# A change to a kernel

A Trainium2 kernel in Tile for eight cores. Each change is traced through the code before it is run; then its result is given, and at the end why.

## The inputs

From the reference program:

~~~python
kernel_name = 'mk_conv_preact_d2_conv_nchw512_r2_31fa46'
~~~

The reference program's inputs, by name, type and shape, before any split over the cores:

~~~text
x: bfloat16 [8, 256, 32, 32]
L0_conv_w_sta: bfloat16 [128, 256, 1, 1]
L0_conv_b_sta: bfloat16 [128]
L0_conv_w_cv1: bfloat16 [256, 512, 1, 1]
L0_conv_b_cv1: bfloat16 [256]
L0_conv_w_cv2: bfloat16 [256, 512, 1, 1]
L0_conv_b_cv2: bfloat16 [256]
L0_conv_w_cvend: bfloat16 [256, 512, 1, 1]
L0_conv_b_cvend: bfloat16 [256]
L0_conv_w_dwh: bfloat16 [512, 1, 1, 3]
L0_conv_b_dwh: bfloat16 [512]
L0_conv_w_dwv: bfloat16 [512, 1, 3, 1]
L0_conv_b_dwv: bfloat16 [512]
L0_conv_w_ddwh: bfloat16 [512, 1, 1, 3]
L0_conv_b_ddwh: bfloat16 [512]
L0_conv_w_ddwv: bfloat16 [512, 1, 3, 1]
L0_conv_b_ddwv: bfloat16 [512]
L0_conv_w_c1: bfloat16 [512, 512, 1, 1]
L0_conv_b_c1: bfloat16 [512]
L1_conv_w1: bfloat16 [256, 256]
L1_conv_w2: bfloat16 [256, 256]
~~~

## The kernel

This version passes the check below.

~~~python
import numpy as np
import ml_dtypes
import concourse.bass as bass
import concourse.tile as tile
from concourse import mybir
ALL = ("core_a", "core_b", "hbm")
BF = mybir.dt.bfloat16
F32 = mybir.dt.float32
ACTF = mybir.ActivationFunctionType
OP = mybir.AluOpType
AX = mybir.AxisListType
def input_shard_spec():
    return {"x": (ALL, None, None, None)}
def _consts():
    ident = np.eye(128, dtype=np.float32)
    bandw = np.zeros((128, 8, 32), np.float32)
    for s in range(128):
        r, c = divmod(s, 32)
        for j in range(8):
            for co in range(32):
                if abs(r + 2 - j) <= 2 and abs(c - co) <= 2:
                    bandw[s, j, co] = 1.0
    i64 = np.tile(np.eye(64, dtype=np.float32), (2, 1))
    cb = np.concatenate([ident, 225.0 * ident, bandw.reshape(128, 256), i64], axis=1)
    g = np.kron(np.eye(16, dtype=np.float32), np.full((8, 8), 0.125, np.float32))
    cf = np.concatenate([g, ident], axis=1)
    return cb.astype(ml_dtypes.bfloat16), cf.astype(np.float32)
def kernel(tc, ins, outs):
    nc = tc.nc
    out = outs[0]
    cb_np, cf_np = _consts()
    cb_d = nc.inline_tensor(cb_np, name="cst_b")
    cf_d = nc.inline_tensor(cf_np, name="cst_f")
    LN_EPS = float(np.log(1e-6))
    with (
        tc.sbuf_pool(name="sb", bufs=1) as sb,
        tc.sbuf_pool(name="wk", bufs=3) as wk,
        tc.sbuf_pool(name="wl", bufs=1) as wl,
    ):
        pre0 = nc.scalar.preload_act_table_set("silu_and_others")
        xb = sb.tile([128, 2, 1024], BF, name="xb")
        xv = ins["x"][0].rearrange("(t p) h w -> t p (h w)", p=128)
        cf = sb.tile([128, 256], F32, name="cf")
        cb = sb.tile([128, 576], BF, name="cb")
        def load_w(name, ot, kk, eng):
            t = wl.tile([128, ot, kk], BF, name="w_" + name)
            s_ = ins[name]
            s_ = s_[:, :, 0, 0] if len(s_.shape) == 4 else s_[:, :]
            eng.dma_start(out=t[:], in_=s_.rearrange("(t p) k -> p t k", p=128))
            return t
        bnames = ["sta", "cv1", "cv2", "cvend", "dwv", "ddwv", "c1"]
        bn = [1, 2, 2, 2, 4, 4, 4]
        NB = sum(bn)
        brow = sb.tile([NB, 128], BF, name="brow")
        boff = {}
        o = 0
        for n, k in zip(bnames, bn):
            boff[n] = o
            o += k
        def load_b(n, k, eng):
            eng.dma_start(
                out=brow[boff[n] : boff[n] + k, :], in_=ins["L0_conv_b_" + n][:].rearrange("(t p) -> t p", p=128)
            )
        nc.sync.dma_start(out=xb[:, 0, :], in_=xv[0])
        nc.scalar.dma_start(out=xb[:, 1, :], in_=xv[1])
        nc.gpsimd.dma_start(out=cf[:], in_=cf_d[:, :])
        wn_sta = load_w("L0_conv_w_sta", 1, 256, nc.sync)
        nc.scalar.dma_start(out=cb[:], in_=cb_d[:, :])
        gmat, identf = cf[:, 0:128], cf[:, 128:256]
        ident, ident225 = cb[:, 0:128], cb[:, 128:256]
        bandw = cb[:, 256:512]
        i64 = cb[:, 512:576]
        bsta = sb.tile([1, 128], BF, name="bsta")
        nc.sync.dma_start(out=bsta[:], in_=ins["L0_conv_b_sta"][:].unsqueeze(0))
        wn_cv1 = load_w("L0_conv_w_cv1", 2, 512, nc.sync)
        wn_cv2 = load_w("L0_conv_w_cv2", 2, 512, nc.sync)
        wn_c1 = load_w("L0_conv_w_c1", 4, 512, nc.sync)
        wn_ce = load_w("L0_conv_w_cvend", 2, 512, nc.sync)
        wn_2 = load_w("L1_conv_w2", 2, 256, nc.sync)
        wn_1 = load_w("L1_conv_w1", 2, 256, nc.sync)
        half = sb.tile([128, 4], F32, name="half")
        nc.gpsimd.memset(half[:], -0.5)
        ones = sb.tile([1, 128], F32, name="ones")
        nc.gpsimd.memset(ones[:], 1.0)
        oneb = sb.tile([1, 2], BF, name="oneb")
        nc.gpsimd.memset(oneb[:], 0.0)
        nc.gpsimd.memset(oneb[:, 0:1], 1.0)
        NEG = -3.0e38
        y1p = []
        for k in range(4):
            t = sb.tile([128, 36, 32], BF, name=f"y1p{k}")
            if k < 3:
                nc.gpsimd.memset(t[:, 0:2, :], NEG)
                nc.gpsimd.memset(t[:, 34:36, :], NEG)
            y1p.append(t)
        hbuf = sb.tile([128, 32, 36], BF, name="hbuf")
        nc.gpsimd.memset(hbuf[:, :, 0:2], NEG)
        nc.gpsimd.memset(hbuf[:, :, 34:36], NEG)
        dwH = sb.tile([128, 2, 4, 3], BF, name="dwH")
        dwV = sb.tile([128, 2, 4, 2, 3], BF, name="dwV")
        for i, n in enumerate(["dwh", "ddwh"]):
            nc.sync.dma_start(
                out=dwH[:, i, :, :], in_=ins["L0_conv_w_" + n][:].rearrange("(t p) a b c -> p t (a b c)", p=128)
            )
        for i, n in enumerate(["dwv", "ddwv"]):
            for hf in range(2):
                nc.sync.dma_start(
                    out=dwV[64 * hf : 64 * hf + 64, i, :, :, :].rearrange("p t j k -> p (t j) k"),
                    in_=ins["L0_conv_w_" + n][:].rearrange("(t p) a b c -> p t (a b c)", p=64),
                )
        for n, k in zip(bnames, bn):
            load_b(n, k, nc.sync)
        brow2 = sb.tile([16, 2, 64], BF, name="brow2")
        for i, n in enumerate(["dwh", "ddwh"]):
            for dp in range(2):
                nc.sync.dma_start(
                    out=brow2[8 * i : 8 * i + 8, dp, :], in_=ins["L0_conv_b_" + n][:].rearrange("(t p) -> t p", p=64)
                )
        EPE, EPL, EACT, EDVE = (
            mybir.EngineType.PE, mybir.EngineType.Pool, mybir.EngineType.Activation, mybir.EngineType.DVE
        )
        ENG = {EPE, EPL, EACT, EDVE}
        groups = [list(range(8))]
        recv = sb.tile([128, 8, 4, 512], BF, name="recv")
        cwrap = sb.tile([1, 3, 8, 16], F32, name="cevery")
        vC = [None] * 4
        x2 = sb.tile([128, 2, 1024], BF, name="x2")
        f = sb.tile([128, 2, 1024], BF, name="f")
        with tc.collective(replica_groups=groups, shared_outs=[recv[:], cwrap[:]], sems=7) as cc:
            with tc.manual_schedule(engines=ENG), tc.psum_pool(name="pa", bufs=1) as pa:
                def bank(name, dt=F32):
                    return pa.tile([128, 512 if dt == F32 else 1024], dt, name=name, tag="bk", bufs=8)
                def transpose_w(wn, wt, ot, blks, eng):
                    flat = wt[:].rearrange("p k o -> p (k o)")
                    pt = bank("wtp", BF)
                    b0 = blks[0]
                    for j, bl in enumerate(blks):
                        k, oo = divmod(bl, ot)
                        nc.tensor.transpose(pt[:, j * 128 : (j + 1) * 128], wn[:, oo, k * 128 : (k + 1) * 128], ident)
                    n = len(blks) * 128
                    def evac(eng):
                        eng_copy = nc.scalar.copy if eng == "act" else nc.vector.tensor_copy
                        eng_copy(flat[:, b0 * 128 : b0 * 128 + n], pt[:, 0:n])
                    if eng is None:
                        return evac
                    evac(eng)
                def wtile(name, ot, kt):
                    return sb.tile([128, kt, ot * 128], BF, name=name)
                wt_sta, wt_cv1, wt_cv2 = wtile("wt_sta", 1, 2), wtile("wt_cv1", 2, 4), wtile("wt_cv2", 2, 4)
                wt_c1, wt_ce, wt_2 = wtile("wt_c1", 4, 4), wtile("wt_ce", 2, 4), wtile("wt_2", 2, 2)
                R8 = list(range(8))
                mv = sb.tile([128, 2, 2], F32, name="mva")
                sta = [sb.tile([128, 2, 6], F32, name=f"sta{t}") for t in range(2)]
                def aggr1(t):
                    nc.vector.bn_aggr(mv[:, t, :], sta[t][:])
                def ex2(t):
                    nc.vector.scalar_tensor_tensor(
                        mv[:, t, 1:2], mv[:, t, 0:1], mv[:, t, 0:1], mv[:, t, 1:2], OP.mult, OP.add
                    )
                def bn1(t, h):
                    nc.vector.bn_stats(sta[t][:, h, :], xb[:, t, h * 512 : (h + 1) * 512])
                bn1(0, 0)
                bn1(0, 1)
                bn1(1, 0)
                aggr1(0)
                bn1(1, 1)
                ex2(0)
                aggr1(1)
                ex2(1)
                transpose_w(wn_sta, wt_sta, 1, [0, 1], "act")
                transpose_w(wn_cv1, wt_cv1, 2, R8, "act")
                gpt = bank("gpt")
                gp = gpt[:, 0:4]
                nc.tensor.matmul(gp, gmat, mv[:].rearrange("p a b -> p (a b)"), start=True, stop=True)
                g = sb.tile([128, 2, 2], F32, name="ga")
                nc.vector.tensor_copy(g[:].rearrange("p a b -> p (a b)"), gp)
                msq = sb.tile([128, 2], F32, name="msq")
                nc.vector.tensor_mul(msq[:], g[:, :, 0], g[:, :, 0])
                var = sb.tile([128, 2], F32, name="vara")
                nc.vector.scalar_tensor_tensor(var[:], g[:, :, 1], 1e-5, msq[:], OP.add, OP.subtract)
                rstd = sb.tile([128, 2], F32, name="rstda")
                nc.gpsimd.tensor_tensor(rstd[:], var[:], half[:, 0:2], OP.pow)
                transpose_w(wn_cv2, wt_cv2, 2, R8, "act")
                ws = sb.tile([128, 2, 128], BF, name="ws")
                for t in range(2):
                    nc.vector.tensor_scalar(ws[:, t, :], wt_sta[:, t, :], rstd[:, t : t + 1], None, OP.mult)
                nmr = sb.tile([128, 2], F32, name="nmra")
                nc.vector.scalar_tensor_tensor(nmr[:], g[:, :, 0], -1.0, rstd[:], OP.mult, OP.mult)
                nmh = sb.tile([128, 2, 2], BF, name="nmh")
                nc.vector.tensor_copy(nmh[:, :, 0], nmr[:])
                nc.vector.tensor_sub(nmh[:, :, 1], nmr[:], nmh[:, :, 0])
                zp0, zp1, bpt = bank("zp0"), bank("zp1"), bank("bpt")
                bp2 = bpt[:, 0:2]
                bst = sb.tile([128, 1], F32, name="bst")
                for n, zp in enumerate((zp0, zp1)):
                    for t in range(2):
                        nc.tensor.matmul(
                            zp[:], ws[:, t, :], xb[:, t, n * 512 : (n + 1) * 512], start=(t == 0), stop=(t == 1)
                        )
                    if n == 0:
                        nc.tensor.matmul(bp2, bsta[:], oneb[:], start=True, stop=False)
                        for t in range(2):
                            nc.tensor.matmul(bp2, wt_sta[:, t, :], nmh[:, t, :], start=False, stop=(t == 1))
                        nc.vector.tensor_reduce(bst[:], bp2, AX.X, OP.add)
                pm0 = sb.tile([128, 2], F32, name="pm0")
                for n, zp in enumerate((zp0, zp1)):
                    nc.scalar.activation(
                        y1p[0][:, 2 + 16 * n : 18 + 16 * n, :], zp[:].rearrange("p (h w) -> p h w", w=32),
                        ACTF.Silu, bias=bst[:],
                    )
                    nc.vector.tensor_reduce(pm0[:, n : n + 1], y1p[0][:, 2 + 16 * n : 18 + 16 * n, :], AX.XY, OP.max)
                pre1 = nc.scalar.preload_act_table_set("natural_log_exp_and_others")
                negr = sb.tile([128, 1], F32, name="negr")
                nege = sb.tile([128, 1], F32, name="nege")
                rcap = sb.tile([1, 1], F32, name="rcap")
                bankA = bank("bankA", BF)
                bankB = bank("bankB", BF)
                vS = bankA[:].rearrange("p (t c) -> p t c", c=128)
                yT = bankB[:, 0:512].rearrange("p (t c) -> p t c", c=128)
                smr = bankB[0:1, 512:768].bitcast(F32)
                smc = bankB[:, 768:1024].bitcast(F32)
                def exchange(pm, k):
                    nc.tensor.transpose(smr, pm, identf)
                    c = sb.tile([1, 1], F32, name=f"c{k}")
                    nc.vector.tensor_reduce(c[:], smr, AX.X, OP.max)
                    mine = sb.tile([1, 16], F32, name=f"mine{k}")
                    nc.vector.tensor_copy(mine[:], c[:].to_broadcast([1, 16]))
                    inc = cc.remote_dma_broadcast_einops(
                        cwrap[:, k], mine[:], remote_sem=cc.sems[k], repeat="R p f -> S p R f"
                    )
                    cc.wait_inc(cc.sems[k], inc, acquire=[cwrap[:, k]])
                    return c
                def eps_max(k):
                    cg = sb.tile([1, 1], F32, name=f"cg{k}")
                    junk = sb.tile([1, 8], F32, name=f"junk{k}")
                    nc.vector.tensor_scalar(
                        junk[:], cwrap[:, k, :, 0], rcap[:], NEG, OP.min, OP.max, accum_out=cg[:]
                    )
                    return cg
                def eps_rest(k, cg):
                    nc.tensor.matmul(smc[:, 1 + k : 2 + k], ones[:], cg[:], start=True, stop=True)
                    e = sb.tile([128, 1], F32, name=f"eg{k}")
                    nc.scalar.activation(e[:], smc[:, 1 + k : 2 + k], ACTF.Exp, bias=nege[:])
                    return e
                def y1rows(k, t):
                    return y1p[k][:, 2 + 4 * t : 6 + 4 * t, :].rearrange("p a b -> p (a b)")
                def band_mm(dst, lhs, t, b, started):
                    lo, hi = max(0, 4 * t - 2, 16 * b), min(32, 4 * t + 6, 16 * b + 16)
                    if lo >= hi:
                        return
                    off = (lo - (4 * t - 2)) * 32
                    nn = (hi - lo) * 32
                    nc.tensor.matmul(
                        dst[:, lo * 32 - 512 * b : lo * 32 - 512 * b + nn], lhs, bandw[:, off : off + nn],
                        start=not started[b], stop=False, skip_group_check=True,
                    )
                    started[b] = True
                dgH = sb.tile([128, 2, 4, 3, 64], BF, name="dgH")
                dgV = sb.tile([128, 2, 4, 2, 3, 64], BF, name="dgV")
                def build_diag(i):
                    nc.gpsimd.tensor_tensor(
                        dgH[:, i].rearrange("p t k c -> p (t k) c"),
                        i64.unsqueeze(1).to_broadcast([128, 12, 64]),
                        dwH[:, i].rearrange("p t k -> p (t k)").unsqueeze(2).to_broadcast([128, 12, 64]),
                        OP.mult,
                    )
                    for tt in range(2):
                        nc.gpsimd.tensor_tensor(
                            dgV[:, i, 2 * tt : 2 * tt + 2].rearrange("p t j k c -> p (t j k) c"),
                            i64.unsqueeze(1).to_broadcast([128, 12, 64]),
                            dwV[:, i, 2 * tt : 2 * tt + 2].rearrange("p t j k -> p (t j k)").unsqueeze(2).to_broadcast([128, 12, 64]),
                            OP.mult,
                        )
                xs = sb.tile([128, 8, 128], BF, name="ys0")
                for t in range(8):
                    nc.tensor.transpose(vS[:, t, :], y1rows(0, t), ident)
                nc.vector.tensor_max(pm0[:, 0:1], pm0[:, 0:1], pm0[:, 1:2])
                nc.vector.tensor_copy(xs[:, 0:4, :], vS[:, 0:4, :])
                c = exchange(pm0[:, 0:1], 0)
                nc.tensor.matmul(smc[:, 0:1], ones[:], c[:], start=True, stop=True)
                c1a = transpose_w(wn_c1, wt_c1, 4, R8, None)
                nc.vector.tensor_scalar(negr[:], smc[:, 0:1], -1.0, None, OP.mult)
                nc.vector.tensor_scalar(nege[:], smc[:, 0:1], -1.0, LN_EPS, OP.mult, OP.add)
                nc.vector.tensor_scalar(rcap[:], c[:], 55.0, None, OP.add)
                nc.vector.tensor_copy(xs[:, 4:8, :], vS[:, 4:8, :])
                build_diag(0)
                n2 = wk.tile([128, 34, 32], BF, name="n2", tag="n2", bufs=1)
                n4 = wk.tile([128, 32, 32], BF, name="n4", tag="n4", bufs=1)
                m2 = wk.tile([128, 32, 34], BF, name="m2", tag="m2", bufs=1)
                m4 = wk.tile([128, 32, 32], BF, name="m4", tag="m4", bufs=1)
                m5 = wk.tile([128, 32, 32], BF, name="m5", tag="m5", bufs=1)
                def y1max(k):
                    src = y1p[k]
                    return [
                        lambda: nc.vector.tensor_max(n2[:], src[:, 0:34, :], src[:, 1:35, :]),
                        lambda: nc.vector.tensor_max(n4[:], n2[:, 0:32, :], n2[:, 2:34, :]),
                        lambda: nc.vector.tensor_max(hbuf[:, :, 2:34], n4[:], src[:, 4:36, :]),
                        lambda: nc.vector.tensor_max(m2[:], hbuf[:, :, 0:34], hbuf[:, :, 1:35]),
                        lambda: nc.vector.tensor_max(m4[:], m2[:, :, 0:32], m2[:, :, 2:34]),
                        lambda: nc.vector.tensor_max(m5[:], m4[:], hbuf[:, :, 4:36]),
                    ]
                def y1sum(y1s, sp_):
                    for b in range(2):
                        st_ = [False, False]
                        for t in range(8):
                            band_mm(sp_[b], y1s[:, t, :], t, b, st_)
                def y1fin(k, sp_):
                    for b in range(2):
                        nc.tensor.matmul(
                            sp_[b][:], ident225, m5[:].rearrange("p a b -> p (a b)")[:, b * 512 : (b + 1) * 512],
                            start=False, stop=True, skip_group_check=True,
                        )
                def y1evac(k, sp_):
                    for b in range(2):
                        nc.scalar.activation(
                            y1p[k][:, 2 + 16 * b : 18 + 16 * b, :], sp_[b][:].rearrange("p (h w) -> p h w", w=32),
                            ACTF.Copy, scale=0.004,
                        )
                bias = sb.tile([128, NB], F32, name="bias")
                bias2 = sb.tile([128, 16], F32, name="bias2")
                y1s = xs
                vs = [xs[:, 0:4, :], xs[:, 4:8, :]]
                sp_ = None
                zc = {}
                def cv_mm(ct, ks, ns=(0, 1)):
                    wt = wt_cv1 if ct < 2 else wt_cv2
                    oo = ct % 2
                    for k in ks:
                        for n in ns:
                            if ct < 2 or k == 0:
                                r = y1p[k][:, 2 + 16 * n : 18 + 16 * n, :]
                            else:
                                r = vC[k][:, 512 * n : 512 * n + 512]
                            nc.tensor.matmul(
                                zc[ct][n][:], wt[:, k, oo * 128 : (oo + 1) * 128], r, start=(k == 0), stop=(k == 3),
                                skip_group_check=True,
                            )
                def yt_half(k, b, y1n):
                    for t in range(4):
                        nc.tensor.transpose(yT[:, t, :], y1rows(k, 4 * b + t), ident)
                for k in range(3):
                    eb = wk.tile([128, 8, 128], BF, name=f"e{k}", tag="eb", bufs=2)
                    ev = wk.tile([128, 8, 128], BF, name=f"ev{k}", tag="evb", bufs=2)
                    mx = y1max(k)
                    for h in range(2):
                        nc.scalar.activation(eb[:, 4 * h : 4 * h + 4, :], vs[h], ACTF.Exp, bias=negr[:])
                    if k == 0:
                        mx[0]()
                        c1a("act")
                    else:
                        y1fin(k, sp_)
                        y1evac(k, sp_)
                    for h in range(2):
                        nc.vector.tensor_mul(ev[:, 4 * h : 4 * h + 4, :], eb[:, 4 * h : 4 * h + 4, :], vs[h])
                        if k > 0 and h == 0:
                            exch_c()
                    den, num = [bank("d0"), bank("d1")], [bank("n0"), bank("n1")]
                    sd, sn = [False, False], [False, False]
                    y1n = None
                    if k > 0:
                        y1n = sb.tile([128, 8, 128], BF, name=f"y1s{k}")
                    for t in range(4):
                        band_mm(den[0], eb[:, t, :], t, 0, sd)
                    for t in range(4):
                        band_mm(num[0], ev[:, t, :], t, 0, sn)
                    band_mm(den[0], eb[:, 4, :], 4, 0, sd)
                    if k > 0:
                        yt_half(k, 0, y1n)
                        nc.scalar.copy(y1n[:, 0:4, :], yT[:])
                    for t in range(3, 8):
                        band_mm(den[1], eb[:, t, :], t, 1, sd)
                    band_mm(num[0], ev[:, 4, :], 4, 0, sn)
                    if k > 0:
                        mx[0]()
                    mx[1]()
                    cg = eps_max(k)
                    if k == 0:
                        ep = eps_rest(k, cg)
                    for t in range(3, 8):
                        band_mm(num[1], ev[:, t, :], t, 1, sn)
                    if k > 0:
                        ep = eps_rest(k, cg)
                        yt_half(k, 1, y1n)
                        nc.scalar.copy(y1n[:, 4:8, :], yT[:])
                        y1s = y1n
                    mx[2]()
                    mx[3]()
                    sp_ = [bank("sp0"), bank("sp1")]
                    y1sum(y1s, sp_)
                    mx[4]()
                    vn = sb.tile([128, 1024], BF, name=f"vC{k+1}")
                    vC[k + 1] = vn
                    lnd = wk.tile([128, 2, 512], F32, name=f"ln{k}", tag="lnd", bufs=1)
                    pmk = sb.tile([128, 2], F32, name=f"pmk{k+1}")
                    for h in range(2):
                        nc.scalar.activation(lnd[:, h, :], den[h][:], ACTF.Ln, bias=ep[:])
                        nc.scalar.activation(lnd[:, h, :], lnd[:, h, :], ACTF.Exp, scale=-1.0)
                    if k == 2:
                        mx[5]()
                        y1fin(3, sp_)
                        for b in range(2):
                            nc.vector.tensor_scalar(
                                y1p[3][:, 2 + 16 * b : 18 + 16 * b, :], sp_[b][:].rearrange("p (h w) -> p h w", w=32),
                                0.004, None, OP.mult,
                            )
                        zc[0] = [bank("z00"), bank("z01")]
                        cv_mm(0, [0, 1, 2, 3])
                        zc[1] = [bank("z10"), bank("z11")]
                        cv_mm(1, [0, 1, 2, 3])
                    for h in range(2):
                        vh = vn[:, 512 * h : 512 * h + 512]
                        if k < 2:
                            init = NEG if h == 0 else pmk[:, 0:1]
                            nc.vector.tensor_tensor_reduce(
                                vh, num[h][:], lnd[:, h, :], 1.0, init, OP.mult, OP.max, pmk[:, h : h + 1]
                            )
                            for t in range(4):
                                nc.tensor.transpose(vS[:, 4 * h + t, :], vh[:, t * 128 : (t + 1) * 128], ident)
                            if h == 0:
                                mx[5]()
                        else:
                            nc.vector.tensor_mul(vh, num[h][:], lnd[:, h, :])
                    vs = [vS[:, 0:4, :], vS[:, 4:8, :]]
                    if k < 2:
                        def exch_c(pmk=pmk, k=k):
                            exchange(pmk[:, 1:2], k + 1)
                            if k == 0:
                                build_diag(1)
                nc.scalar.preload_act_table_set("silu_and_others")
                ycat = [sb.tile([128, 32, 32], BF, name=f"y{ct}") for ct in range(4)]
                def cv_evac(ct):
                    bo = (boff["cv1"] if ct < 2 else boff["cv2"]) + ct % 2
                    for n in range(2):
                        nc.scalar.activation(
                            ycat[ct][:].rearrange("p a b -> p (a b)")[:, 512 * n : 512 * n + 512], zc[ct][n][:],
                            ACTF.Silu, bias=bias[:, bo : bo + 1],
                        )
                zc[2] = [bank("z20"), bank("z21")]
                cv_mm(2, [0, 1, 2])
                bps = bank("bps", BF)
                nc.tensor.transpose(bps[:, 0:NB], brow[:], ident[0:NB, 0:NB])
                nc.tensor.transpose(bps[:, 32:48], brow2[:].rearrange("a b c -> a (b c)"), ident[0:16, 0:16])
                nc.vector.tensor_copy(bias[:], bps[:, 0:NB])
                nc.vector.tensor_copy(bias2[:], bps[:, 32:48])
                zc[3] = [bank("z30"), bank("z31")]
                cv_mm(3, [0, 1, 2])
                cv_mm(2, [3])
                cv_mm(3, [3])
                for ct in (0, 1, 2, 3):
                    cv_evac(ct)
                transpose_w(wn_c1, wt_c1, 4, list(range(8, 16)), "dve")
                transpose_w(wn_ce, wt_ce, 2, R8, "dve")
                transpose_w(wn_2, wt_2, 2, [0, 1, 2, 3], "dve")
                cur = list(ycat)
                for i in range(4):
                    cv = i // 2
                    dil = 1 + cv
                    for ct in range(4):
                        z = [bank("zd0"), bank("zd1")]
                        if i % 2 == 0:
                            for tap in (1, 0, 2):
                                s = (tap - 1) * dil
                                for j in range(2):
                                    c0, c1 = max(16 * j, -s), min(16 * j + 16, 32 - s)
                                    for b in range(2):
                                        ps_ = slice(64 * b, 64 * b + 64)
                                        nc.tensor.matmul(
                                            z[b][64 * j : 64 * j + 64, :].rearrange("p (h w) -> p h w", w=16)[
                                                :, :, c0 - 16 * j : c1 - 16 * j
                                            ],
                                            dgH[ps_, cv, ct, tap, :], cur[ct][ps_, :, c0 + s : c1 + s],
                                            start=(tap == 1), stop=(tap == 2), skip_group_check=True,
                                        )
                            d = wk.tile([128, 2, 32, 16], BF, name=f"dh{ct}_{i}", tag="dh", bufs=4)
                            df = d[:].rearrange("p b h w -> p b (h w)")
                            bo = 8 * cv + 2 * ct
                            nc.scalar.activation(df[:, 0, :], z[0][:], ACTF.Identity, bias=bias2[:, bo : bo + 1])
                            nc.vector.tensor_scalar(df[:, 1, :], z[1][:], bias2[:, bo + 1 : bo + 2], None, OP.add)
                        else:
                            for tap in (1, 0, 2):
                                s = (tap - 1) * dil
                                r0, r1 = max(0, -s), min(32, 32 - s)
                                for j in range(2):
                                    for b in range(2):
                                        ps_ = slice(64 * b, 64 * b + 64)
                                        nc.tensor.matmul(
                                            z[b][64 * j : 64 * j + 64, :].rearrange("p (h w) -> p h w", w=16)[:, r0:r1, :],
                                            dgV[ps_, cv, ct, j, tap, :], cur[ct][ps_, j, r0 + s : r1 + s, :],
                                            start=(tap == 1), stop=(tap == 2), skip_group_check=True,
                                        )
                            if i == 3:
                                d = sb.tile([128, 32, 32], BF, name=f"dv{ct}_{i}")
                            else:
                                d = wk.tile([128, 32, 32], BF, name=f"dv{ct}_{i}", tag="dv", bufs=4)
                            bo = boff["dwv" if i == 1 else "ddwv"] + ct
                            o_ap = d[:].rearrange("p h (b w) -> p b h w", b=2)
                            nc.scalar.activation(
                                o_ap[:, 0], z[0][:].rearrange("p (h w) -> p h w", w=16), ACTF.Identity,
                                bias=bias[:, bo : bo + 1],
                            )
                            nc.vector.tensor_scalar(
                                o_ap[:, 1], z[1][:].rearrange("p (h w) -> p h w", w=16), bias[:, bo : bo + 1], None, OP.add
                            )
                        cur[ct] = d
                yac = []
                for oo in range(4):
                    z = [bank("zu0"), bank("zu1")]
                    ya = sb.tile([128, 1024], BF, name=f"ya{oo}")
                    for n in range(2):
                        for k in range(4):
                            nc.tensor.matmul(
                                z[n][:], wt_c1[:, k, oo * 128 : (oo + 1) * 128],
                                cur[k][:, 16 * n : 16 * n + 16, :], start=(k == 0), stop=(k == 3),
                            )
                        nc.vector.scalar_tensor_tensor(
                            ya[:, 512 * n : 512 * n + 512], z[n][:], bias[:, boff["c1"] + oo : boff["c1"] + oo + 1],
                            ycat[oo][:, 16 * n : 16 * n + 16, :].rearrange("p a b -> p (a b)"), OP.add, OP.mult,
                        )
                    yac.append(ya)
                bst2 = [sb.tile([128, 2, 6], F32, name=f"stb{oo}") for oo in range(2)]
                def ce_mm(z, oo, n, ks):
                    for k in ks:
                        nc.tensor.matmul(
                            z[:], wt_ce[:, k, oo * 128 : (oo + 1) * 128], yac[k][:, n * 512 : (n + 1) * 512],
                            start=(k == 0), stop=(k == 3), skip_group_check=True,
                        )
                l0 = sb.tile([128, 2, 1024], BF, name="l0")
                def ce_silu(z, oo, n):
                    hs = slice(n * 512, n * 512 + 512)
                    nc.scalar.activation(
                        l0[:, oo, hs], z[:], ACTF.Silu, bias=bias[:, boff["cvend"] + oo : boff["cvend"] + oo + 1]
                    )
                def ce_add(oo, n):
                    hs = slice(n * 512, n * 512 + 512)
                    nc.vector.tensor_add(x2[:, oo, hs], l0[:, oo, hs], xb[:, oo, hs])
                def ce_bn(oo, n):
                    hs = slice(n * 512, n * 512 + 512)
                    nc.vector.bn_stats(bst2[oo][:, n, :], x2[:, oo, hs])
                gst = {}
                def gn_a1(oo):
                    mv = sb.tile([128, 2], F32, name=f"mvb{oo}")
                    nc.vector.bn_aggr(mv[:], bst2[oo][:])
                    gst[oo] = [mv]
                def gn_a2(oo):
                    mv = gst[oo][0]
                    nc.vector.scalar_tensor_tensor(mv[:, 1:2], mv[:, 0:1], mv[:, 0:1], mv[:, 1:2], OP.mult, OP.add)
                def gn_mm(oo):
                    gp = bank("gpb")[:, 0:2]
                    nc.tensor.matmul(gp, gmat, gst[oo][0][:], start=True, stop=True)
                    gst[oo] = gp
                def gn_b1(oo):
                    g = sb.tile([128, 2], F32, name=f"gb{oo}")
                    nc.vector.tensor_copy(g[:], gst[oo])
                    gst[oo] = g
                def gn_b2(oo):
                    g = gst[oo]
                    nv = sb.tile([128, 1], F32, name=f"nvb{oo}")
                    nc.vector.scalar_tensor_tensor(nv[:], g[:, 0:1], g[:, 0:1], g[:, 1:2], OP.mult, OP.subtract)
                    gst[oo] = (g, nv)
                def gn_b3(oo):
                    g, nv = gst[oo]
                    var = sb.tile([128, 1], F32, name=f"varb{oo}")
                    nc.vector.tensor_scalar(var[:], nv[:], -1.0, 1e-5, OP.mult, OP.add)
                    rs_ = sb.tile([128, 1], F32, name=f"rstdb{oo}")
                    nc.gpsimd.tensor_tensor(rs_[:], var[:], half[:, 0:1], OP.pow)
                    nm_ = sb.tile([128, 1], F32, name=f"nmrb{oo}")
                    gst[oo] = (g, rs_, nm_)
                def gn_c(oo):
                    g, rs_, nm_ = gst[oo]
                    nc.vector.scalar_tensor_tensor(nm_[:], g[:, 0:1], -1.0, rs_[:], OP.mult, OP.mult)
                    for h in range(2):
                        hs = slice(h * 512, h * 512 + 512)
                        nc.vector.tensor_scalar(f[:, oo, hs], x2[:, oo, hs], rs_[:], nm_[:], OP.mult, OP.add)
                z0 = [bank("ze00"), bank("ze01")]
                ce_mm(z0[0], 0, 0, [0, 1, 2])
                ce_mm(z0[1], 0, 1, [0, 1, 2])
                ce_mm(z0[0], 0, 0, [3])
                ce_mm(z0[1], 0, 1, [3])
                z1 = [bank("ze10"), bank("ze11")]
                ce_mm(z1[0], 1, 0, [0, 1, 2, 3])
                ce_mm(z1[1], 1, 1, [0, 1, 2, 3])
                ce_silu(z0[0], 0, 0)
                ce_silu(z0[1], 0, 1)
                ce_silu(z1[0], 1, 0)
                ce_silu(z1[1], 1, 1)
                nc.scalar.preload_act_table_set("exp_and_others")
                ce_add(0, 0)
                ce_bn(0, 0)
                ce_add(0, 1)
                ce_add(1, 0)
                ce_bn(0, 1)
                ce_bn(1, 0)
                gn_a1(0)
                ce_add(1, 1)
                gn_a2(0)
                ce_bn(1, 1)
                gn_mm(0)
                gn_b1(0)
                gn_a1(1)
                gn_b2(0)
                gn_a2(1)
                gn_b3(0)
                gn_mm(1)
                gn_b1(1)
                gn_b2(1)
                gn_b3(1)
                gn_c(0)
                gn_c(1)
            with tc.manual_schedule(engines=ENG), tc.psum_pool(name="pt", bufs=2) as pt_:
                def s_t():
                    return pt_.tile([128, 1024], F32, name="s_t", tag="s")
                def t_t():
                    return pt_.tile([128, 4, 128], F32, name="t_t", tag="t")
                def z_t():
                    return pt_.tile([128, 2, 256], F32, name="z_t", tag="z")
                kp = sb.tile([128, 2, 1024], BF, name="kp")
                zk = [s_t(), s_t()]
                for dt_ in range(2):
                    for n in range(2):
                        for ct in range(2):
                            nc.tensor.matmul(
                                zk[ct][:, n * 512 : (n + 1) * 512], wn_1[:, dt_, ct * 128 : (ct + 1) * 128],
                                f[:, dt_, n * 512 : (n + 1) * 512], start=(dt_ == 0), stop=(dt_ == 1), skip_group_check=True,
                            )
                for n in range(2):
                    hs = slice(n * 512, n * 512 + 512)
                    nc.scalar.activation(kp[:, 0, hs], zk[0][:, hs], ACTF.Copy, scale=0.0625)
                    nc.vector.tensor_scalar(kp[:, 1, hs], zk[1][:, hs], 0.0625, None, OP.mult)
                def s_block(nb):
                    s = s_t()
                    for m in range(2):
                        for ct in range(2):
                            nc.tensor.matmul(
                                s[:, m * 512 : (m + 1) * 512], f[:, ct, nb * 128 : (nb + 1) * 128],
                                kp[:, ct, m * 512 : (m + 1) * 512], start=(ct == 0), stop=(ct == 1),
                            )
                    return s
                vt = sb.tile([128, 8, 256], BF, name="vt")
                def v_mm(m2_):
                    z = z_t() if m2_ < 2 else t_t()
                    if m2_ >= 2:
                        z = z[:].rearrange("p a b -> p (a b)").rearrange("p (a b) -> p a b", a=2)
                    else:
                        z = z[:]
                    for m in range(2):
                        for ct in range(2):
                            mm = 2 * m2_ + m
                            nc.tensor.matmul(
                                z[:, m, :], f[:, ct, mm * 128 : (mm + 1) * 128], wt_2[:, ct, :],
                                start=(ct == 0), stop=(ct == 1),
                            )
                    return z
                def v_ev(m2_, z, eng):
                    eng(vt[:, 2 * m2_ : 2 * m2_ + 2, :], z)
                zv = [v_mm(0), v_mm(1)]
                ss = [s_block(0)]
                v_ev(0, zv[0], nc.scalar.copy)
                v_ev(1, zv[1], nc.scalar.copy)
                zv += [v_mm(2), v_mm(3)]
                ss.append(s_block(1))
                pTs, ps, obs = {}, {}, {}
                st8 = {}
                def smax(nb):
                    nmax = sb.tile([128, 1], F32, name=f"nmax{nb}")
                    nc.vector.tensor_reduce(nmax[:], ss[nb][:], AX.X, OP.max, negate=True)
                    st8[nb] = nmax
                def sexp(nb):
                    p = wk.tile([128, 1024], BF, name=f"p{nb}", tag="pt", bufs=3)
                    ssum = sb.tile([128, 1], F32, name=f"ssum{nb}")
                    nc.scalar.activation(p[:], ss[nb][:], ACTF.Exp, bias=st8[nb][:], accum_out=ssum[:])
                    ps[nb] = (p, ssum)
                def sdiag(nb):
                    p, ssum = ps[nb]
                    rs = sb.tile([128, 1], F32, name=f"rs{nb}")
                    nc.vector.reciprocal(rs[:], ssum[:])
                    dm = sb.tile([128, 128], BF, name=f"dm{nb}")
                    nc.vector.tensor_scalar(dm[:], ident, rs[:], None, OP.mult)
                    ps[nb] = (p, dm)
                def t_mm(nb):
                    q, nn = divmod(nb, 2)
                    if nn == 0:
                        pTs[q] = wk.tile([128, 8, 256], BF, name=f"pT{q}", tag="pTt", bufs=3)
                    p, dm = ps[nb]
                    tps = []
                    for g_ in range(2):
                        tp = t_t()
                        for mt in range(4):
                            nc.tensor.matmul(
                                tp[:, mt, :], p[:, (4 * g_ + mt) * 128 : (4 * g_ + mt + 1) * 128], dm[:], start=True, stop=True
                            )
                        tps.append(tp)
                    ps[nb] = tps
                def t_ev(nb, g_, eng):
                    q, nn = divmod(nb, 2)
                    eng(pTs[q][:, 4 * g_ : 4 * g_ + 4, nn * 128 : (nn + 1) * 128], ps[nb][g_][:])
                zo = {}
                def pv(q, dt_):
                    if dt_ == 0:
                        zo[q] = z_t()
                    for mt in range(8):
                        nc.tensor.matmul(
                            zo[q][:, dt_, :], vt[:, mt, dt_ * 128 : (dt_ + 1) * 128], pTs[q][:, mt, :],
                            start=(mt == 0), stop=(mt == 7),
                        )
                def pv_out(q, dt_):
                    if dt_ == 0:
                        obs[q] = sb.tile([128, 2, 256], BF, name=f"ob{q}")
                    nc.vector.tensor_add(
                        obs[q][:, dt_, :], zo[q][:, dt_, :], x2[:, dt_, q * 256 : (q + 1) * 256]
                    )
                def ship(q):
                    inc = cc.remote_dma_broadcast_einops(
                        recv[:, :, q, :], obs[q][:].rearrange("p a b -> p (a b)"), remote_sem=cc.sems[3 + q],
                        repeat="R p f -> S p R f",
                    )
                    cc.wait_inc(cc.sems[3 + q], inc, acquire=[recv[:, :, q, :]])
                    ov = out[:].rearrange("b (t p) h w -> t p b (h w)", p=128)
                    for t in range(2):
                        nc.sync.dma_start(
                            out=ov[t][:, :, q * 256 : (q + 1) * 256],
                            in_=recv[:, :, q, t * 256 : (t + 1) * 256],
                        )
                smax(0)
                v_ev(2, zv[2], nc.vector.tensor_copy)
                sexp(0)
                smax(1)
                v_ev(3, zv[3], nc.scalar.copy)
                for nb in range(8):
                    sdiag(nb)
                    if nb < 7:
                        sexp(nb + 1)
                    if nb < 6:
                        ss.append(s_block(nb + 2))
                    t_mm(nb)
                    t_ev(nb, 0, nc.scalar.copy)
                    if nb < 6:
                        smax(nb + 2)
                    t_ev(nb, 1, nc.vector.tensor_copy)
                    if nb >= 2:
                        pq, pd = (nb - 2) // 2, nb % 2
                        pv(pq, pd)
                        pv_out(pq, pd)
                        if pd == 1:
                            ship(pq)
                for dt_ in range(2):
                    pv(3, dt_)
                    pv_out(3, dt_)
                ship(3)
~~~

## The check

Each version is built for the chip and then run in the instruction-level simulator with its race detector on. The run must end, and the outputs must be finite and agree with the reference within bounds. A version can fail by a data race, a semaphore race, a deadlock, NaN or inf, wrong values, a read of memory that it has not written, or a refusal by the build. The simulator fills memory that was never written with NaN and refuses most reads of bytes that still belong to an earlier tile. Tile gives a tile its slot at its first write; tiles of one tag take their slots in the order in which the code first writes them, while other ready work may be reordered; a deadlock over slots is found when the kernel is built.

## Change 1, to the kernel above

~~~diff
--- before.py
+++ after.py
@@ -3,6 +3,12 @@
 import concourse.bass as bass
 import concourse.tile as tile
 from concourse import mybir
+from concourse.libnrt import (
+    TRN2_NUM_CORES_PER_NODE,
+    PhysicalAddress,
+    get_dma_mask_from_physical,
+    logical_to_physical_core_id,
+)
 ALL = ("core_a", "core_b", "hbm")
 BF = mybir.dt.bfloat16
 F32 = mybir.dt.float32
@@ -11,6 +17,13 @@
 AX = mybir.AxisListType
 def input_shard_spec():
     return {"x": (ALL, None, None, None)}
+def _to_rank0_plan(node_id_4):
+    phys = [logical_to_physical_core_id(lg, node_id_4, trn_type="TRN2") for lg in range(TRN2_NUM_CORES_PER_NODE)]
+    plan = {}
+    for lg, ps in enumerate(phys):
+        pd = phys[lg - lg % 8]
+        plan[ps] = (lg % 8, pd, 0 if pd == ps else get_dma_mask_from_physical(ps, pd))
+    return plan
 def _consts():
     ident = np.eye(128, dtype=np.float32)
     bandw = np.zeros((128, 8, 32), np.float32)
@@ -126,7 +139,7 @@
         vC = [None] * 4
         x2 = sb.tile([128, 2, 1024], BF, name="x2")
         f = sb.tile([128, 2, 1024], BF, name="f")
-        with tc.collective(replica_groups=groups, shared_outs=[recv[:], cwrap[:]], sems=7) as cc:
+        with tc.collective(replica_groups=groups, shared_outs=[recv[:], cwrap[:]], sems=8) as cc:
             with tc.manual_schedule(engines=ENG), tc.psum_pool(name="pa", bufs=1) as pa:
                 def bank(name, dt=F32):
                     return pa.tile([128, 512 if dt == F32 else 1024], dt, name=name, tag="bk", bufs=8)
@@ -708,18 +721,31 @@
                     nc.vector.tensor_add(
                         obs[q][:, dt_, :], zo[q][:, dt_, :], x2[:, dt_, q * 256 : (q + 1) * 256]
                     )
-                def ship(q):
-                    inc = cc.remote_dma_broadcast_einops(
-                        recv[:, :, q, :], obs[q][:].rearrange("p a b -> p (a b)"), remote_sem=cc.sems[3 + q],
-                        repeat="R p f -> S p R f",
-                    )
-                    cc.wait_inc(cc.sems[3 + q], inc, acquire=[recv[:, :, q, :]])
-                    ov = out[:].rearrange("b (t p) h w -> t p b (h w)", p=128)
-                    for t in range(2):
-                        nc.sync.dma_start(
-                            out=ov[t][:, :, q * 256 : (q + 1) * 256],
-                            in_=recv[:, :, q, t * 256 : (t + 1) * 256],
-                        )
+                ov = out[:].rearrange("b (t p) h w -> t p b (h w)", p=128)
+                plans = {par: _to_rank0_plan(par) for par in (0, 1)}
+                phys_inc = {
+                    (par, pd): sum(bin(m).count("1") for r, d, m in plans[par].values() if d == pd and r)
+                    for par in (0, 1)
+                    for pd in {v[1] for v in plans[par].values()}
+                }
+                def ship(i, q, ds):
+                    sem = cc.sems[3 + i]
+                    lo, hi = ds[0] * 256, ds[-1] * 256 + 256
+                    qs = slice(q * 256, q * 256 + 256)
+                    for arm in tc.SwitchCoreId([EPL], n=2 * TRN2_NUM_CORES_PER_NODE):
+                        par = arm.node_id_4 & 1
+                        r, pd, mask = plans[par][arm.pa.phys]
+                        if r == 0:
+                            cc.wait_inc(sem, phys_inc[(par, pd)], acquire=[recv[:, 1:8, q, lo:hi]])
+                        else:
+                            pa = PhysicalAddress.from_phys(pd)
+                            cc.remote_dma(
+                                recv[:, r, q, lo:hi], obs[q][:].rearrange("p a b -> p (a b)")[:, lo:hi],
+                                remote_sem=sem, pid=pa.pnc, routing_id=pa.rid, dma_engine_mask=mask,
+                            )
+                    for t in ds:
+                        nc.sync.dma_start(out=ov[t][:, 0, qs], in_=obs[q][:, t, :])
+                        nc.sync.dma_start(out=ov[t][:, 1:8, qs], in_=recv[:, 1:8, q, t * 256 : (t + 1) * 256])
                 smax(0)
                 v_ev(2, zv[2], nc.vector.tensor_copy)
                 sexp(0)
@@ -741,8 +767,8 @@
                         pv(pq, pd)
                         pv_out(pq, pd)
                         if pd == 1:
-                            ship(pq)
+                            ship(pq, pq, [0, 1])
                 for dt_ in range(2):
                     pv(3, dt_)
                     pv_out(3, dt_)
-                ship(3)
+                    ship(3 + dt_, 3, [dt_])
~~~

### Trace

1. Hunks in the diff's order:
- Imports add `TRN2_NUM_CORES_PER_NODE`, `PhysicalAddress`, `get_dma_mask_from_physical` and `logical_to_physical_core_id`.
- `_to_rank0_plan` maps each physical core to (rank in its group of eight, physical core of rank 0, DMA engine mask).
- `sems=7` becomes `sems=8`.
- `ship(q)` becomes `ship(i, q, ds)`. The broadcast of `obs[q]` into `recv[:, :, q, :]` on every core is removed. A switch over cores on Pool replaces it: rank 0 waits, the others send one slice to rank 0. The output DMAs split into row 0 from `obs` and rows 1 to 7 from `recv`.
- The calls become `ship(pq, pq, [0, 1])` and, inside the last loop, `ship(3 + dt_, 3, [dt_])`.

2. Is every semaphore index within the eight? The exchange uses `cc.sems[0..2]`. The main loop calls ship at nb = 3, 5, 7 with pq = 0, 1, 2, giving sems 3, 4, 5. The last loop gives i = 3 and 4, so sems 6 and 7. The highest index is 7 and eight exist. No ship semaphore is used twice, so two shipments never fill one count.

3. Are the slices legal? For `ds=[0, 1]`, lo = 0 and hi = 512. For `[0]` they are 0 and 256, for `[1]` 256 and 512. The flattened `obs[q]` is [128, 512], and `recv[:, r, q, lo:hi]` has the same shape, [128, hi-lo]. The output side `ov[t][:, 0, qs]` is [128, 256] and matches `obs[q][:, t, :]`. `ov[t][:, 1:8, qs]` is [128, 7, 256] and matches `recv[:, 1:8, q, t * 256 : (t + 1) * 256]`. Shapes agree on all five calls.

4. Is `obs[3]` complete when it is shipped in halves? `pv_out(3, 0)` writes `obs[3][:, 0, :]`, and the first call sends columns 0:256, which are exactly that half. `pv_out(3, 1)` then writes columns 256:512, which the second call sends. No unwritten half is sent, and each `obs` has its own name, so no slot is reused.

5. Does the local `pa` hide the PSUM pool? `pa = PhysicalAddress.from_phys(pd)` is local to `ship`, while `bank` refers to the outer name. `arm.pa.phys` is an attribute. There is no clash.

6. Can rank 0's wait be met too early, or never? It waits for the sum of popcounts of the masks of the seven sources: `for r, d, m in plans[par].values() if d == pd and r`. All seven shares are needed if each engine in a mask adds one. The Trainium skill says that a DMA's participating engines each post a +1 on completion, and that software-generated DMAs have all 16 engines post. How `remote_dma` counts under a mask is not in the printed lines. The count is deliberate and per path, and nothing printed contradicts it; this stays open as a minor risk.

7. Could a peer write rank 0's `recv` too soon? Each byte of rows 1 to 7 is written once, with no earlier local tile access to `recv`. The three exchanges precede every shipment and each core waits on them. On rank 0, `acquire=[recv[:, 1:8, q, lo:hi]]` covers what the later output DMA reads. That closes the race on rank 0.

8. Which waits went with the removed block? The old `cc.wait_inc(cc.sems[3 + q], inc, acquire=[recv[:, :, q, :]])` ran on all eight cores. Now it runs only in the arm with r == 0. The question is what fills `recv[:, 1:8, ...]` on ranks 1 to 7.

9. Take rank 3, q = 0. The plan gives r = 3, with pd the physical core of rank 0. Its arm runs `cc.remote_dma(recv[:, r, q, lo:hi], ...)` with `pid=pa.pnc`, so the bytes land in rank 0's SBUF. No other core sends to rank 3, because every plan entry's destination is `phys[lg - lg % 8]`. No memset or local copy writes `recv` anywhere in the kernel. So rank 3's `recv` is never written.

10. Is the output read confined to rank 0? The loop `for t in ds:` stands outside `for arm in tc.SwitchCoreId(...)`. Every core therefore issues `nc.sync.dma_start(out=ov[t][:, 1:8, qs], in_=recv[:, 1:8, q, t * 256 : (t + 1) * 256])`. On rank 3 at q = 0 this reads 7 rows of 256 bf16 for each of 128 partitions that nothing wrote. The same holds at q = 1, q = 2 and both halves of q = 3. The acquire in rank 0's arm may satisfy Tile's static tracking, so the build need not object; the bytes are still unwritten at run time on the other cores.

11. Does row 0 stay right on those cores? `ov[t][:, 0, qs]` takes the local `obs[q]`. On rank 0 that is batch 0, as wanted. On rank 3 it is batch 3 placed in row 0, a second difference from the full output that every core produced before the change.

12. Could the results of ranks 1 to 7 go unread? Only `input_shard_spec` is printed; which cores' outputs are compared is not shown. The name `_to_rank0_plan` indicates that the output is expected from rank 0 alone. If so, rank 0's copy is complete: row 0 from its own `obs`, rows 1 to 7 after the counted wait. The stated rule still lists a read of memory that the version has not written, with no exemption for a core.

13. Can it hang? Ranks 1 to 7 do not wait on the ship semaphores, and rank 0's wait depends only on unconditional sends. There is no cycle of waits, apart from the count left open in step 6.

14. Weighing: the `recv` read on seven of eight cores meets unwritten memory on every schedule, at the first shipment, and would carry NaN into those cores' rows 1 to 7. The misplaced row 0 comes behind it, and the increment count is only a possibility. The forecast is a failure by a read of unwritten memory, with real doubt because only rank 0's output may be examined and a plain copy of filler may go unremarked.

Verdict before the run: it reads memory that it has not written, or goes out of bounds (chance of passing: 42 in 100).

### Result

The version read memory that it had not written, or went out of bounds.

~~~text
concourse.bass_interp.WorkerFailure: Worker process crashed during simulation: 2 (exit code 1), 3 (exit code 1), 4 (exit code 1), 5 (exit code 1), 6 (exit code 1), 7 (exit code 1), 8 (exit code 1)
Worker 2 raised RuntimeError: Attempt to read data for sbuf tensor recv_168 (id: 29) accessed memory that's uninitialized
(The other workers' errors are in this exception's `raised`, and on stderr.)
~~~

## Trying a fix

Step 10 found it: `recv_168` is `recv`, and workers 2 to 8 are the seven ranks that nobody sends to. The `recv` output DMA must run only in the r == 0 arm, on Pool, the switch's engine; filling `recv` would only hide the read.

~~~diff
--- before.py
+++ after.py
@@ -738,4 +738,8 @@
                         if r == 0:
                             cc.wait_inc(sem, phys_inc[(par, pd)], acquire=[recv[:, 1:8, q, lo:hi]])
+                            for t in ds:
+                                nc.gpsimd.dma_start(
+                                    out=ov[t][:, 1:8, qs], in_=recv[:, 1:8, q, t * 256 : (t + 1) * 256]
+                                )
                         else:
                             pa = PhysicalAddress.from_phys(pd)
@@ -746,5 +750,4 @@
                     for t in ds:
                         nc.sync.dma_start(out=ov[t][:, 0, qs], in_=obs[q][:, t, :])
-                        nc.sync.dma_start(out=ov[t][:, 1:8, qs], in_=recv[:, 1:8, q, t * 256 : (t + 1) * 256])
                 smax(0)
                 v_ev(2, zv[2], nc.vector.tensor_copy)
~~~

Only rank 0 now reads `recv`, after its arm's count; the other ranks read just their own `obs`. Pool on rank 0 waits inside the arm, but its peers' sends need nothing from it there, so no cycle arises. The new risks are DMAs inside a Pool switch, the count under the mask, and a check that reads rows 1 to 7 of `out` on other ranks. The names point to rank 0 alone, so a pass is somewhat likelier. Chance of passing: 62 in 100.

The patched version passed the check.

The run confirms that confining the `recv` reads to rank 0 suffices in the simulator; the patched version was not run on a chip. The patch cures the fault. Here `cc.wait_inc` itself executes nothing and holds no engine; what waits for the count on rank 0's Pool is the DMA out of `recv`, which is now issued there. "nobody sends to" holds for `recv` only: the exchanges still reach them. "must run only in the r == 0 arm, on Pool" is too strong: a switch that includes Sync could be another place, though it was not run.

## Why change 1 failed

The rule that decides the case comes from the check and the message: SBUF memory that nothing has written on a core may not be read there by a DMA, whichever core it is. A `cc.wait_inc` supplies no bytes. The join pads the other arms' count to rank 0's total, so after the switch the read goes ahead on the sending cores over SBUF that nothing filled.

Before the change the broadcast filled `recv` on all eight cores, and each core's wait acquired it before the read.

On a chip (not run) the failing version's sending cores would copy leftover SBUF bytes into their own `out`; rank 0's rows come from its own `obs` and counted arrivals, so only the checker objects.

The trace in hindsight. The forecast was right, and by the real cause: steps 9 and 10 decided it. Step 13 is false in "Ranks 1 to 7 do not wait on the ship semaphores": the join pads their count to rank 0's total, and in the failing version their later `recv` reads wait for it; no hang follows. Step 10's remark on static tracking was a guess, though the build did accept the version. Step 6's doubt about the mask count is settled for the simulator, since the patched version keeps those counts. So is step 12's about which cores are compared: the patched version never writes rows 1 to 7 of `out` on the sending ranks, and passes. Step 11's misplaced row 0 also stays in the patched version, so it was not a failure. Step 14's "would carry NaN" did not come about: the simulator refused the read itself, which also answers its doubt that a plain copy of filler may go unremarked.

To carry over. When a broadcast to all cores becomes a gather to one, check every read of the receive buffer left outside the per-core switch: the cores that only send execute it too, over bytes nobody wrote.
